# A change to a kernel

A Trainium2 kernel in raw Bass for eight cores. Each change is traced through the code before it is run; then its result is given, and at the end why.

## The inputs

From the reference program:

~~~python
kernel_name = 'mk_adaln_d1_jaxref_1024_ee6137'
def setup_inputs(seed: int = 0):
    np.random.seed(seed)
    _w = jnp.asarray
    def _L0_attn_setup():
        import math
        import jax, jax.numpy as jnp
        import numpy as np
        EMB = 1024
        HEADS = 16
        HEAD_DIM = EMB // HEADS
        def _srms_norm(x, eps=1e-12):
            dtype = x.dtype
            xf = x.astype(jnp.float32)
            scale = 1.0 / math.sqrt(x.shape[-1])
            n = jnp.linalg.norm(xf * scale, axis=-1, keepdims=True)
            return (xf / jnp.maximum(n, eps)).astype(dtype)
        key = jax.random.key(seed)
        ks = jax.random.split(key, 6)
        b, l = (4, 4096)
        x = jax.random.normal(ks[0], (b, l, EMB), dtype=jnp.float32)
        std = math.sqrt(2.0 / (EMB + EMB))
        Wq = jax.random.normal(ks[1], (EMB, EMB), dtype=jnp.float32) * std
        Wk = jax.random.normal(ks[2], (EMB, EMB), dtype=jnp.float32) * std
        Wv = jax.random.normal(ks[3], (EMB, EMB), dtype=jnp.float32) * std
        Wu = jax.random.normal(ks[4], (EMB, EMB), dtype=jnp.float32) * std
        Wo = jax.random.normal(ks[5], (EMB, EMB), dtype=jnp.float32) * std
        return {'x': x, 'Wq': Wq, 'Wk': Wk, 'Wv': Wv, 'Wu': Wu, 'Wo': Wo}
    _L0_attn_in = _L0_attn_setup()
    def _L0_ffn_setup():
        import jax, jax.numpy as jnp
        import numpy as np
        QMAX = 127.0
        EPS = 1e-08
        def _quantize_per_token(x):
            amax = jnp.clip(jnp.max(jnp.abs(x), axis=-1, keepdims=True), EPS, None)
            scale = amax / QMAX
            x_q = jnp.clip(jnp.round(x / scale), -128, 127)
            return (x_q, scale)
        def _quantize_per_channel(w):
            amax = jnp.clip(jnp.max(jnp.abs(w), axis=-1, keepdims=True), EPS, None)
            scale = amax / QMAX
            w_q = jnp.clip(jnp.round(w / scale), -128, 127)
            return (w_q, scale)
        key = jax.random.key(seed)
        k1, k2, k3 = jax.random.split(key, 3)
        B, S, DIN, DOUT = (8, 4096, 1024, 1024)
        x = jax.random.normal(k1, (B, S, DIN), dtype=jnp.float32)
        weight = jax.random.normal(k2, (DOUT, DIN), dtype=jnp.float32) * 0.02
        bias = jax.random.normal(k3, (DOUT,), dtype=jnp.float32)
        return {'x': x, 'weight': weight, 'bias': bias}
    _L0_ffn_in = _L0_ffn_setup()
    _L0_c = _w((lambda *s: np.random.randn(*s).astype(np.float32) * 0.05)(8, 1024))
    _L0_wmod = _w((lambda *s: np.random.randn(*s).astype(np.float32) * 0.05)(1024, 6 * 1024) * (1024 ** -0.5))
    _d = {
        "L0_attn_x": _L0_attn_in["x"],
        "L0_attn_Wq": _L0_attn_in["Wq"],
        "L0_attn_Wk": _L0_attn_in["Wk"],
        "L0_attn_Wv": _L0_attn_in["Wv"],
        "L0_attn_Wu": _L0_attn_in["Wu"],
        "L0_attn_Wo": _L0_attn_in["Wo"],
        "L0_ffn_weight": _L0_ffn_in["weight"],
        "L0_ffn_bias": _L0_ffn_in["bias"],
        "L0_c": _L0_c,
        "L0_wmod": _L0_wmod,
    }
    _x0 = _d["L0_attn_x"]
    _d["L0_attn_x"] = jax.random.normal(jax.random.fold_in(jax.random.key(seed), 1), (8, 2048, 1024), dtype=_x0.dtype)
    del _x0
    return _d
~~~

## The kernel

This version passes the check below.

~~~python
import math
import numpy as np
import concourse.bass as bass
import concourse.mybir as mybir
from concourse.bass_utils import run_bass_kernel_spmd
F32 = mybir.dt.float32
BF16 = mybir.dt.bfloat16
F16 = mybir.dt.float16
AF = mybir.ActivationFunctionType
ALU = mybir.AluOpType
AX = mybir.AxisListType.X
D = 1024
T = 2048
NT = 4
NG = 16
NC = 8
HALF = 1536.0
UP = 1024.0
XR = 5
SR = 3
class Queue:
    def __init__(self, nc, name):
        self.sem = nc.alloc_semaphore("s_" + name)
        self.items = []
        self.n = 0
    def do(self, fn, *after, inc=True):
        self.items.append(([t for t in after if t is not None], fn, self.sem if inc else None, 1))
        if inc:
            self.n += 1
        return (self.sem, self.n)
    def dma(self, slot, out, in_, *after, add=False):
        slot.n += 16
        how = {"accum_op": ALU.add} if add else {}
        self.items.append(([t for t in after if t is not None],
                           lambda e: e.dma_start(out=out, in_=in_, **how), slot.sem, 16))
        return (slot.sem, slot.n)
    def emit(self, eng):
        seen = {}
        for after, fn, sem, step in self.items:
            need = {}
            for s, v in after:
                if v > need.get(s.name, (s, 0))[1]:
                    need[s.name] = (s, v)
            for s, v in need.values():
                if v > seen.get(s.name, 0):
                    eng.wait_ge(s, v)
                    seen[s.name] = v
            if fn is None:
                continue
            ins = fn(eng)
            if sem is not None:
                ins.then_inc(sem, step)
class Slot:
    def __init__(self, nc, name):
        self.sem = nc.alloc_semaphore("d_" + name)
        self.n = 0
def build_nc():
    nc = bass.Bass("TRN2", target_bir_lowering=False,
                   detect_race_conditions=False)
    def dram(name, shape, dt=F32, kind="ExternalInput"):
        return nc.dram_tensor(name, shape, dt, kind=kind)
    d_x = dram("x_tm", [T, D])
    d_w = {w: dram(w, [128, 2, NC, 512]) for w in ("wv", "wq", "wu")}
    d_w["wk"] = dram("wk", [128, NC, D])
    d_wo = dram("wo", [128, NC, D])
    d_fw = dram("ffn_w", [128, NC, D])
    d_fb = dram("ffn_b", [128, NC])
    d_cr = dram("c_row", [1, D])
    d_wa = dram("wmod_a", [128, NC, 2 * D])
    d_wb = dram("wmod_b", [128, 4, NC, D])
    d_rows = dram("rows", [6, D], kind="Internal")
    d_idb = dram("ident_bf", [128, 128], BF16)
    d_idh = dram("ident_h", [128, 128], F16)
    d_blk = dram("blocks_bf", [128, 128], BF16)
    d_out = dram("out_tm", [T, D], kind="ExternalOutput")
    BASE, CAP = 17440, 229368
    size = {F32: 4, BF16: 2, F16: 2}
    cur = [BASE]
    def sb(name, shape, dt=F32, at=None):
        nbytes = int(np.prod(shape[1:])) * size[dt]
        off = cur[0] if at is None else at
        if at is None:
            cur[0] = off + ((nbytes + 31) // 32) * 32
        assert off + nbytes <= CAP, f"SBUF overflow: {name} {off + nbytes - CAP}"
        return nc.alloc_sbuf_tensor_at(name, list(shape), dt, offset=off)
    h1_at = cur[0]
    h1 = sb("h1", [128, NT, NC, 512], BF16)
    wk_at = cur[0]
    wk = sb("wk_s", [128, NC, D], BF16)
    wv_at = cur[0]
    wv = sb("wv_s", [128, 2, NC, 512], BF16)
    wq_at = cur[0]
    wq = sb("wq_s", [128, 2, NC, 512], BF16)
    wu = sb("wu_s", [128, 2, NC, 512], BF16)
    wo = sb("wo_s", [128, NC, D], BF16)
    stage_at = cur[0]
    stage = [sb(f"stage{j}", [128, 2048]) for j in range(SR)]
    silr = sb("silr", [128, D])
    row_g = sb("row_g", [128, D])
    row_cb = sb("row_cb", [128, D])
    row_sb = sb("row_sb", [128, D])
    row_gbb = sb("row_gbb", [128, D])
    xr = [sb(f"xr{j}", [128, D]) for j in range(XR)]
    tmp_at = cur[0]
    xh = [sb(f"xh{j}", [128, D], BF16) for j in range(4)]
    kT = [sb(f"kT{j}", [128, D], BF16) for j in range(4)]
    vT = [sb(f"vT{j}", [128, D], BF16) for j in range(4)]
    tmp_end = cur[0]
    wa = [sb(f"wa{j}", [128, 2048], at=wq_at + 8192 * j) for j in range(NC)]
    xe = {g: sb(f"xe{g}", [128, D], at=h1_at + 16384 + 4096 * (g - 5)) for g in (5, 6, 7)}
    kT1 = [sb(f"kT1{j}", [128, D], BF16, at=h1_at + 24576 + 2048 * j) for j in range(4)]
    c_row = sb("c_row", [1, D], at=tmp_at)
    id_b = sb("id_b", [128, 128], BF16)
    id_h = sb("id_h", [128, 128], F16)
    blk = sb("blk", [128, 128], BF16)
    bias_c = sb("bias_c", [128, NC])
    on_f = sb("on_f", [1, 128])
    mod_c = [sb(f"mod_c{v}", [128, NC]) for v in range(4)]
    id_f = sb("id_f", [128, 128])
    ws_t = sb("ws_t", [NC, 128])
    warm = sb("warm", [128, 1])
    sgn_c = sb("sgn_c", [128, NC])
    abs_c = sb("abs_c", [128, NC])
    gbb_c = sb("gbb_c", [128, NC])
    sa_c = sb("sa_c", [128, NC])
    ca_c = sb("ca_c", [128, NC])
    ca1 = sb("ca1", [128, NC])
    ws_c = sb("ws_c", [128, NC])
    wm_c = sb("wm_c", [128, NC])
    wr_c = sb("wr_c", [128, NC])
    cst = sb("cst", [128, 4])
    halfc, nhalf, mhalf, upc = (cst[:, j:j + 1] for j in range(4))
    bn6 = [sb(f"bn6_{j}", [128, 12]) for j in range(4)]
    mv = [sb(f"mv{j}", [128, 2]) for j in range(4)]
    rt = [sb(f"rt{j}", [128, 1]) for j in range(4)]
    nmr = [sb(f"nmr{j}", [128, 1]) for j in range(4)]
    b6 = [sb(f"b6_{j}", [128, 12]) for j in range(2)]
    m2 = [sb(f"m2_{j}", [128, 2]) for j in range(2)]
    s2 = [sb(f"s2_{j}", [128, 2]) for j in range(2)]
    sq = [sb(f"sq_{j}", [128, 1]) for j in range(2)]
    nm = [sb(f"nm_{j}", [128, 1]) for j in range(2)]
    ve = [sb(f"ve{j}", [128, 1]) for j in range(2)]
    r2 = [sb(f"r2_{j}", [128, 1]) for j in range(2)]
    am = [sb(f"am{j}", [128, 1]) for j in range(2)]
    xs = [sb(f"xs{j}", [128, 1]) for j in range(4)]
    rs = [sb(f"rs{j}", [128, 1]) for j in range(2)]
    kv_bd = sb("kv_bd", [128, NC, 128], BF16)
    fq = sb("fq", [128, NC, D], BF16, at=wk_at)
    q_s = sb("q_s", [128, NC, 512], BF16, at=wv_at)
    u_s = [sb("u_s0", [128, NC, 512], BF16, at=wv_at + 8192),
           sb("u_s1", [128, NC, 512], BF16, at=tmp_at + 8192)]
    wi = [sb(f"wi{j}", [128, D], F16, at=tmp_at + 2048 * j) for j in range(8)]
    xq = [sb(f"xq{j}", [128, D], F16, at=stage_at + 16384 + 2048 * j) for j in range(2)]
    xqT = [sb(f"xqT{j}", [128, NC, 128], BF16, at=stage_at + 20480 + 2048 * j) for j in range(2)]
    osq = [sb(f"osq{j}", [128, 512], BF16, at=tmp_at + 16384 + 1024 * j) for j in range(2)]
    rn = [sb(f"rn{j}", [128, 512], F32, at=tmp_at + 18432 + 2048 * j) for j in range(2)]
    scr = sb("scr", [128, D], BF16, at=tmp_at + 22528)
    assert tmp_at + 24576 <= tmp_end
    h2 = [sb(f"h2_{j}", [128, D], F32, at=stage_at + 4096 * j) for j in range(4)]
    pb = [nc.alloc_psum_tensor(f"pb{i}", [128, 512], F32) for i in range(8)]
    def bank16(i, dt=BF16):
        return pb[i][:].bitcast(dt)
    PE, DVE, ACT, POOL, SP = (Queue(nc, n) for n in ("pe", "dve", "act", "pool", "sp"))
    sl_x = {POOL: [Slot(nc, f"x{j}") for j in range(XR)],
            SP: [Slot(nc, f"xb{j}") for j in range(XR)]}
    sl_f = [Slot(nc, f"fill{j}") for j in range(NT)]
    sl_o = [Slot(nc, f"o{j}") for j in range(XR)]
    sl_y = [Slot(nc, f"y{j}") for j in range(4)]
    sl_z = [Slot(nc, f"z{j}") for j in range(2)]
    sl_s = [Slot(nc, f"st{j}") for j in range(SR)]
    sl_a = [Slot(nc, f"a{j}") for j in range(NC)]
    sl_w = {(w, hf): Slot(nc, f"{w}{hf}") for w in ("wv", "wq", "wu") for hf in range(2)}
    sl_e = {g: Slot(nc, f"xe{g}") for g in (5, 6, 7)}
    sl_k8 = [Slot(nc, f"wk{dc}") for dc in range(NC)]
    sl_c = Slot(nc, "const")
    sl_r = Slot(nc, "crow")
    sl_p = [Slot(nc, f"put{k}") for k in range(6)]
    sl_g = [Slot(nc, f"get{k}") for k in range(6)]
    x_tok = {}
    x_free = {}
    def xbuf(g):
        return xe[g] if g in xe else xr[g % XR]
    def x_prev(g):
        return g - 2 * XR if g - XR in xe else g - XR
    def load_x(q, key, g, after):
        s = key % XR
        if key in xe:
            x_tok[key] = q.dma(sl_e[key], xe[key][:], bass.AP(d_x, g * 128 * D, [[D, 128], [1, D]]), *after)
            return
        x_tok[key] = q.dma(sl_x[q][s], xr[s][:],
                           bass.AP(d_x, g * 128 * D, [[D, 128], [1, D]]), *after)
    w_tok = {}
    def load_wk(dc):
        w_tok["wk", dc] = POOL.dma(sl_k8[dc], wk[:, dc], bass.AP(d_w["wk"], dc * D, [[NC * D, 128], [1, D]]))
    def load_w(w, dst, hf, *after):
        w_tok[w, hf] = POOL.dma(sl_w[w, hf], dst[:, hf],
                                bass.AP(d_w[w], hf * NC * 512,
                                        [[2 * NC * 512, 128], [512, NC], [1, 512]]), *after)
    st_tok = {}
    st_free = {}
    wa_free = {}
    stream = ([(d_wb, (v * NC + 2 * c) * D, 4 * NC * D) for v in range(3) for c in range(4)]
              + [(d_wo, 2 * c * D, NC * D) for c in range(4)]
              + [(d_wb, (3 * NC + 2 * c) * D, 4 * NC * D) for c in range(4)]
              + [(d_fw, 2 * c * D, NC * D) for c in range(4)])
    AT = {"ga": 0, "sb": 4, "cb": 8, "wo": 12, "gb": 16, "ffn": 20}
    def load_stage(n, *after):
        if n < len(stream):
            src, off, row = stream[n]
            st_tok[n] = SP.dma(sl_s[n % SR], stage[n % SR][:], bass.AP(src, off, [[row, 128], [1, 2048]]),
                               st_free.get(n - SR), wa_free[NC - 1], *after)
    def staged(n, t):
        st_free[n] = t
        load_stage(n + SR)
    t_cr = SP.dma(sl_r, c_row[:], d_cr.ap())
    wa_tok = {}
    first = {0: (0, 1), 1: (2, 3), 2: (4, 5), 3: (6,), 4: (7,)}
    for dc in range(NC):
        for g in first.get(dc, ()):
            load_x(SP, g, g, ())
        wa_tok[dc] = SP.dma(sl_a[dc], wa[dc][:],
                            bass.AP(d_wa, dc * 2 * D, [[NC * 2 * D, 128], [1, 2048]]))
        if dc == 0:
            SP.dma(sl_c, id_b[:], d_idb.ap())
            SP.dma(sl_c, id_h[:], d_idh.ap())
            SP.dma(sl_c, blk[:], d_blk.ap())
            t_const = SP.dma(sl_c, bias_c[:], d_fb.ap())
    t_ones = DVE.do(lambda e: e.memset(on_f[:], 1.0))
    t_half = DVE.do(lambda e: e.memset(halfc, HALF))
    t_half = DVE.do(lambda e: e.memset(nhalf, -HALF))
    t_up = DVE.do(lambda e: e.memset(upc, math.log(UP)))
    t_mh = DVE.do(lambda e: e.memset(mhalf, -0.5))
    t_kvz = DVE.do(lambda e: e.memset(kv_bd[:], 0.0))
    for hf in range(2):
        t = PE.do(lambda e, hf=hf: e.matmul(pb[4 + hf][:], on_f[0:1, :], c_row[:, 512 * hf:512 * hf + 512],
                                            start=True, stop=True), t_cr, t_ones)
        t_silr = ACT.do(lambda e, hf=hf: e.activation(out=silr[:, 512 * hf:512 * hf + 512], in_=pb[4 + hf][:],
                                                      func=AF.Silu), t)
    xh_tok = {}
    tp_tok = {}
    ev_tok = {}
    mod_tok = {}
    nm_tok = {}
    def stats(g):
        j = g % 4
        x = xbuf(g)
        for hf in range(2):
            t = DVE.do(lambda e, hf=hf: e.bn_stats(
                out=bn6[j][:, 6 * hf:6 * hf + 6], in_=x[:, 512 * hf:512 * hf + 512]), x_tok[g])
        t = DVE.do(lambda e: e.bn_aggr(out=mv[j][:], in_=bn6[j][:]), t, nm_tok.get(g - 4))
        t = POOL.do(lambda e: e.tensor_scalar(out=rt[j][:], in0=mv[j][:, 1:2], scalar1=1e-5, scalar2=None,
                                              op0=ALU.add), t, xh_tok.get(g - 4))
        t = POOL.do(lambda e: e.tensor_tensor(out=rt[j][:], in0=rt[j][:], in1=mhalf, op=ALU.pow), t, t_mh)
        nm_tok[g] = POOL.do(lambda e: e.tensor_scalar(
            out=nmr[j][:], in0=mv[j][:, 0:1], scalar1=rt[j][:, 0:1], scalar2=-1.0,
            op0=ALU.mult, op1=ALU.mult), t)
    def xhat(g):
        i, j = divmod(g, 4)
        x = xbuf(g)
        xh_tok[g] = x_free[g] = ACT.do(lambda e: e.activation(
            out=xh[j][:], in_=x[:], func=AF.Identity, scale=rt[j][:, 0:1], bias=nmr[j][:, 0:1]),
            nm_tok[g], tp_tok.get((i - 1, 3)), t_silr if g < 2 else None)
    def transp(i, c):
        bank = bank16(2 + c % 2)
        for d in range(2):
            dc = 2 * c + d
            for j in range(4):
                tp = PE.do(lambda e, d=d, dc=dc, j=j: e.transpose(
                    out=bank[:, 512 * d + 128 * j:512 * d + 128 * j + 128],
                    in_=xh[j][:, 128 * dc:128 * dc + 128], identity=id_b[:]),
                    xh_tok[4 * i + j], t_const,
                    ev_tok.get((i, 2 * c - 3)) if c >= 2 else ev_tok.get((i - 1, 2 * c + 5)),
                    inc=(d == 1 and j == 3))
        tp_tok[i, c] = tp
        if i == 0:
            t = ACT.do(lambda e: e.copy(
                out=h1[:, i, 2 * c:2 * c + 2],
                in_=bank.rearrange("p (c o) -> p c o", c=2)), tp)
            ev_tok[i, 2 * c] = ev_tok[i, 2 * c + 1] = t
            return
        for d in range(2):
            dc = 2 * c + d
            if i == 1 and c % 2:
                ev_tok[i, dc] = DVE.do(lambda e, d=d, dc=dc: e.tensor_scalar(
                    out=h1[:, i, dc], in0=bank[:, 512 * d:512 * d + 512], scalar1=ca1[:, dc:dc + 1],
                    scalar2=sa_c[:, dc:dc + 1], op0=ALU.mult, op1=ALU.add), tp, mod_tok[dc])
                continue
            ev_tok[i, dc] = ACT.do(lambda e, d=d, dc=dc: e.activation(
                out=h1[:, i, dc], in_=bank[:, 512 * d:512 * d + 512], func=AF.Identity,
                scale=ca1[:, dc:dc + 1], bias=sa_c[:, dc:dc + 1]), tp, mod_tok[dc],
                kv_tok.get((1, 3)) if i == 3 else None)
    ring = {"banks": [4, 5, 6], "n": 0, "free": {}}
    def take():
        b = ring["banks"][ring["n"] % len(ring["banks"])]
        ring["n"] += 1
        return b, ring["free"].get(b)
    def mm8(lhs, rhs, bank, *after, each=None):
        for dc in range(NC):
            t = PE.do(lambda e, dc=dc: e.matmul(pb[bank][:], lhs(dc), rhs(dc),
                                                start=(dc == 0), stop=(dc == NC - 1)),
                      *after, each(dc) if each else None, inc=(dc == NC - 1))
        return t
    b7 = [None]
    k_tok, v_tok, kv_tok = {}, {}, {}
    kp_tok, vp_tok = {}, {}
    def kbuf(i, j):
        return kT1[j] if i == 1 else kT[j]
    def kproj(i, hf, j):
        b, free = take()
        t = kp_tok[i] = mm8(lambda dc: h1[:, i, dc, 128 * j:128 * j + 128], lambda dc: wk[:, dc, 512 * hf:512 * hf + 512],
                            b, free, w_tok["wk", NC - 1], each=lambda dc: ev_tok[i, dc])
        k_tok[i, j] = ring["free"][b] = ACT.do(lambda e: e.activation(
            out=kbuf(i, j)[:, 512 * hf:512 * hf + 512], in_=pb[b][:], func=AF.Relu, scale=0.125),
            t, kv_tok.get((0 if i == 2 else i - 1, j)) if i != 1 else None)
    k_free, k_last = {}, {}
    k_six = list(zip((4, 5, 6, 0, 1, 7), [(hf, j) for hf in range(2) for j in range(4)]))
    def k_step(dc):
        for b, (hf, j) in k_six:
            k_last[b] = PE.do(lambda e, b=b, hf=hf, j=j: e.matmul(
                pb[b][:], h1[:, 0, dc, 128 * j:128 * j + 128], wk[:, dc, 512 * hf:512 * hf + 512],
                start=(dc == 0), stop=(dc == NC - 1)),
                ev_tok[0, dc], w_tok["wk", dc], t_silr, inc=(dc == NC - 1))
        if dc < NC - 1:
            return
        for b, (hf, j) in k_six:
            k_tok[0, j] = k_free[b] = ACT.do(lambda e, b=b, hf=hf, j=j: e.activation(
                out=kT[j][:, 512 * hf:512 * hf + 512], in_=pb[b][:], func=AF.Relu, scale=0.125), k_last[b])
        for b in ring["banks"]:
            ring["free"][b] = k_free[b]
        b7[0] = k_free[7]
    def vproj(i, hf, j):
        b, free = take()
        t = vp_tok[i] = mm8(lambda dc: h1[:, i, dc, 128 * j:128 * j + 128], lambda dc: wv[:, hf, dc],
                            b, free, w_tok["wv", hf])
        v_tok[i, j] = ring["free"][b] = ACT.do(lambda e: e.copy(
            out=vT[j][:, 512 * hf:512 * hf + 512], in_=pb[b][:]), t, kv_tok.get((i - 1, j)))
    def kvprod(i, j):
        for p in range(NC):
            t = PE.do(lambda e, p=p: e.matmul(
                pb[p // 4][:, 128 * (p % 4):128 * (p % 4) + 128],
                kbuf(i, j)[:, 128 * p:128 * p + 128], vT[j][:, 128 * p:128 * p + 128],
                start=(i == 0 and j == 0 and p % 4 == 0),
                stop=(i == NT - 1 and j == 3 and p % 4 == 3)),
                k_tok[i, j], v_tok[i, j], k_free[0], k_free[1], inc=(p == NC - 1))
        kv_tok[i, j] = t
    row_tok, col_tok = {}, {}
    fold_tok = [None]
    put_tok = {}
    def mod_piece(v, c):
        n = AT[("ga", "sb", "cb", "gb")[v]] + c
        s = stage[n % SR]
        for d in range(2):
            col_tok[v] = DVE.do(lambda e, d=d: e.scalar_tensor_tensor(
                out=s[:, D * d:D * d + D], in0=s[:, D * d:D * d + D], scalar=1.0, in1=silr[:],
                op0=ALU.mult, op1=ALU.mult, accum_out=mod_c[v][:, 2 * c + d:2 * c + d + 1]),
                st_tok[n], t_silr)
        staged(n, col_tok[v])
    def put(k, col, *after):
        put_tok[k] = POOL.dma(sl_p[k], bass.AP(d_rows, k * D, [[NC, 128], [1, NC]]), col[:], *after)
    def get(k, row, *after):
        row_tok[k] = POOL.dma(sl_g[k], row[:], bass.AP(d_rows, k * D, [[0, 128], [1, D]]),
                              put_tok[k], *after)
    def mod_fin(v):
        m = mod_c[v]
        t = col_tok[v]
        if v == 2:
            t = DVE.do(lambda e: e.tensor_scalar_add(out=m[:], in0=m[:], scalar1=1.0), t)
        elif v != 1:
            t1 = DVE.do(lambda e: e.tensor_scalar(out=sgn_c[:], in0=m[:], scalar1=0.0, scalar2=2.0,
                                                  op0=ALU.is_ge, op1=ALU.mult), t)
            t = DVE.do(lambda e: e.scalar_tensor_tensor(out=abs_c[:], in0=sgn_c[:], scalar=1.0, in1=m[:],
                                                        op0=ALU.subtract, op1=ALU.mult), t1)
            t = DVE.do(lambda e: e.tensor_scalar_max(out=abs_c[:], in0=abs_c[:], scalar1=0.25), t)
            t = DVE.do(lambda e: e.scalar_tensor_tensor(out=m[:], in0=sgn_c[:], scalar=1.0, in1=abs_c[:],
                                                        op0=ALU.subtract, op1=ALU.mult), t)
        if v == 3:
            t = DVE.do(lambda e: e.tensor_tensor(out=gbb_c[:], in0=m[:], in1=bias_c[:], op=ALU.mult),
                       t, t_const)
        col_tok[v] = t
    def row(v, dst, *after):
        put(v, mod_c[v], col_tok[v])
        get(v, dst, *after)
    def wo_piece(c):
        n = AT["wo"] + c
        s = stage[n % SR]
        for d in range(2):
            t = DVE.do(lambda e, d=d: e.tensor_tensor(
                out=wo[:, 2 * c + d], in0=s[:, 1024 * d:1024 * d + 1024], in1=row_g[:], op=ALU.mult),
                st_tok[n], row_tok[0])
        fold_tok[0] = t
        staged(n, t)
    fw_tok, wi_free, fq_tok = {}, {}, {}
    def ffn_quant(ec):
        c, d = divmod(ec, 2)
        n = AT["ffn"] + c
        w = stage[n % SR][:, 1024 * d:1024 * d + 1024]
        t = DVE.do(lambda e: e.tensor_reduce(
            out=wm_c[:, ec:ec + 1], in_=w, axis=AX, op=ALU.max, apply_absolute_value=True), st_tok[n])
        t = DVE.do(lambda e: e.tensor_scalar(
            out=ws_c[:, ec:ec + 1], in0=wm_c[:, ec:ec + 1], scalar1=1e-8, scalar2=1.0 / 127.0,
            op0=ALU.max, op1=ALU.mult), t)
        t = DVE.do(lambda e: e.reciprocal(out=wr_c[:, ec:ec + 1], in_=ws_c[:, ec:ec + 1]), t)
        fw_tok[ec] = DVE.do(lambda e: e.tensor_scalar(
            out=wi[ec][:], in0=w, scalar1=wr_c[:, ec:ec + 1], scalar2=HALF,
            op0=ALU.mult, op1=ALU.add), t, tp_tok[NT - 1, 3],
            kv_tok[NT - 1, 3] if ec > 3 else None)
        if d:
            staged(n, fw_tok[ec])
    def ffn_transp(ec):
        bank = bank16(7, F16)
        for ic in range(NC):
            tp = PE.do(lambda e, ic=ic: e.transpose(
                out=bank[:, 128 * ic:128 * ic + 128], in_=wi[ec][:, 128 * ic:128 * ic + 128],
                identity=id_h[:]), fw_tok[ec], b7[0], t_const, inc=(ic == NC - 1))
        wi_free[ec] = tp
        b7[0] = fq_tok[ec] = ACT.do(lambda e: e.activation(
            out=fq[:, :, 128 * ec:128 * ec + 128],
            in_=bank.rearrange("p (c o) -> p c o", c=NC), func=AF.Identity, bias=nhalf),
            tp, t_half, kp_tok[NT - 1])
    def wa_sum(dc):
        for col, k in ((ca_c, 0), (sa_c, 1)):
            t = DVE.do(lambda e, col=col, k=k: e.scalar_tensor_tensor(
                out=wa[dc][:, D * k:D * k + D], in0=wa[dc][:, D * k:D * k + D], scalar=1.0, in1=silr[:],
                op0=ALU.mult, op1=ALU.mult, accum_out=col[:, dc:dc + 1]), wa_tok[dc], t_silr)
        wa_free[dc] = t
        mod_tok[dc] = DVE.do(lambda e: e.tensor_scalar_add(
            out=ca1[:, dc:dc + 1], in0=ca_c[:, dc:dc + 1], scalar1=1.0), t)
    def scale(dc):
        ev_tok[0, dc] = DVE.do(lambda e: e.tensor_scalar(
            out=h1[:, 0, dc], in0=h1[:, 0, dc], scalar1=ca1[:, dc:dc + 1], scalar2=sa_c[:, dc:dc + 1],
            op0=ALU.mult, op1=ALU.add), ev_tok[0, dc], mod_tok[dc])
    eight = [(hf, j) for hf in range(2) for j in range(4)]
    scaled = 0
    for dc in range(NC):
        for g in first.get(dc, ()):
            stats(g)
            xhat(g)
            load_wk(g)
        if dc == 1:
            for c in range(4):
                transp(0, c)
        wa_sum(dc)
        while 0 < dc >= scaled:
            scale(scaled)
            k_step(scaled)
            scaled += 1
        if dc > 3:
            transp(1, dc - 4)
    t_idf = DVE.do(lambda e: e.tensor_copy(out=id_f[:], in_=id_b[:]), t_const)
    def more_x(g):
        load_x(POOL, g, g, (x_free[x_prev(g)],))
    load_w("wv", wv, 0, wa_tok[6])
    for g in (8, 9):
        more_x(g)
    load_w("wv", wv, 1)
    for g in (10, 11, 12):
        more_x(g)
    for n in range(SR):
        load_stage(n, w_tok["wv", 0])
    def piece(v, c):
        mod_piece(v, c)
        if c == 3:
            mod_fin(v)
    mods = [lambda v=v, c=c: piece(v, c) for v in range(4) for c in range(4)]
    mods[12:12] = [lambda c=c: wo_piece(c) for c in range(4)]
    def mod():
        if mods:
            mods.pop(0)()
    for hf, j in eight[6:]:
        kproj(0, hf, j)
    for n, (hf, j) in enumerate(eight):
        kproj(1, hf, j)
        if n > 3:
            stats(4 + n)
    for n, (hf, j) in enumerate(eight):
        vproj(0, hf, j)
        if 1 < n < 6:
            xhat(6 + n)
            if n < 5:
                more_x(11 + n)
        mod()
        if n >= 5:
            kvprod(0, n - 5)
    for n, (hf, j) in enumerate(eight):
        vproj(1, hf, j)
        if n == 0:
            kvprod(0, 3)
        if n >= 5:
            kvprod(1, n - 5)
        if n < 4:
            transp(2, n)
            stats(12 + n)
        if n == 3:
            row(0, row_g)
        mod()
    load_w("wq", wq, 0, wa_free[NC - 1])
    row(1, row_sb)
    load_w("wq", wq, 1)
    row(2, row_cb)
    for h in range(2):
        load_w("wu", wu, h)
    for n, (hf, j) in enumerate(eight):
        kproj(2, hf, j)
        if n == 0:
            kvprod(1, 3)
        if n < 4:
            mod()
        else:
            xhat(8 + n)
    row(3, row_g, fold_tok[0])
    put(4, gbb_c, col_tok[3])
    get(4, row_gbb)
    for n, (hf, j) in enumerate(eight):
        vproj(2, hf, j)
        if n >= 5:
            kvprod(2, n - 5)
        if 1 < n < 6:
            transp(3, n - 2)
    for n, (hf, j) in enumerate(eight):
        kproj(3, hf, j)
        if n == 0:
            kvprod(2, 3)
    for n, (hf, j) in enumerate(eight):
        vproj(3, hf, j)
        if n >= 5:
            kvprod(3, n - 5)
    def load_ln():
        ACT.do(lambda e: e.activation(out=warm[:], in_=halfc, func=AF.Ln), t_half)
    load_ln()
    u_tok, q_tok, ou_tok, o_tok = {}, {}, {}, {}
    w_done, f_done = {}, {}
    o_free, s_free = {}, {}
    osq_tok, ln_tok, rn_tok, ot_tok, s_tok = {}, {}, {}, {}, {}
    t_kv = [None]
    x_t, u_bank = {}, {}
    def qproj(i, ec):
        b, free = take()
        t = mm8(lambda dc: wq[:, ec // 4, dc, 128 * (ec % 4):128 * (ec % 4) + 128],
                lambda dc: h1[:, i, dc], b, free, w_tok["wq", ec // 4])
        if i == 0 and ec > 1:
            q_tok[i, ec] = ring["free"][b] = DVE.do(lambda e: e.tensor_scalar(
                out=q_s[:, ec], in0=pb[b][:], scalar1=0.0, scalar2=0.125, op0=ALU.max, op1=ALU.mult),
                t, vp_tok[NT - 1])
            return
        q_tok[i, ec] = ring["free"][b] = ACT.do(lambda e: e.activation(
            out=q_s[:, ec], in_=pb[b][:], func=AF.Relu, scale=0.125), t, vp_tok[NT - 1],
            ou_tok.get((i - 1, ec)))
    def uproj(i, ec):
        b, free = take()
        t = mm8(lambda dc: wu[:, ec // 4, dc, 128 * (ec % 4):128 * (ec % 4) + 128],
                lambda dc: h1[:, i, dc], b, free, w_tok["wu", ec // 4])
        u_bank[i, ec] = b, t
    def usilu(i, ec):
        b, t = u_bank[i, ec]
        u_tok[i, ec] = ring["free"][b] = ACT.do(lambda e: e.activation(
            out=u_s[i % 2][:, ec], in_=pb[b][:], func=AF.Silu), t, vp_tok[NT - 1], kv_tok[NT - 1, 3],
            w_done.get(4 * (i - 2) + 3), wi_free[NC - 1] if i else None)
        ou_tok[i, ec] = DVE.do(lambda e: e.tensor_tensor(
            out=u_s[i % 2][:, ec], in0=q_s[:, ec], in1=u_s[i % 2][:, ec], op=ALU.mult),
            ot_tok[8 * i + ec], u_tok[i, ec])
    def ohead(i, p):
        b = p % 2
        n = 8 * i + p
        o_tok[i, p] = PE.do(lambda e: e.matmul(pb[b][:], kv_bd[:, p], q_s[:, p], start=True, stop=True),
                            q_tok[i, p], t_kv[0], o_free.get(b))
        osq_tok[n] = ACT.do(lambda e: e.activation(out=osq[n % 2][:], in_=pb[b][:], func=AF.Square,
                                                   scale=UP),
                            o_tok[i, p], s_tok.get(n - 2), kv_tok[NT - 1, 3])
    def shead(i, p):
        b = p % 2
        n = 8 * i + p
        s_tok[n] = PE.do(lambda e: e.matmul(pb[2][:], blk[:], osq[n % 2][:], start=True, stop=True),
                         osq_tok[n], ln_tok.get(n - 1), t_const, ev_tok[NT - 1, 7])
        ln_tok[n] = t = ACT.do(lambda e: e.activation(
            out=rn[n % 2][:], in_=pb[2][:], func=AF.Ln, scale=1.0 / 64.0),
            s_tok[n], ot_tok.get(n - 2))
        rn_tok[n] = ACT.do(lambda e: e.activation(
            out=rn[n % 2][:], in_=rn[n % 2][:], func=AF.Exp, scale=-0.5, bias=upc), t, t_up)
        ot_tok[n] = o_free[b] = DVE.do(lambda e: e.scalar_tensor_tensor(
            out=q_s[:, p], in0=rn[n % 2][:], scalar=1e12, in1=pb[b][:],
            op0=ALU.min, op1=ALU.mult), rn_tok[n], o_tok[i, p])
    def last_head(i):
        shead(i, 7)
        usilu(i, 0)
    def xunit(i, n):
        if n < 8:
            qproj(i, n)
            if n > 1:
                shead(i, n - 2)
            if n:
                ohead(i, n - 1)
        else:
            uproj(i, n - 8)
            if n == 8:
                shead(i, 6)
                ohead(i, 7)
                if i == 0:
                    last_head(0)
            else:
                usilu(i, n - 8)
    xq_tok, xqT_tok, y_tok, t_tok = {}, {}, {}, {}
    h_tok, hb_tok, r_tok, am_tok, x_p, sq_tok = {}, {}, {}, {}, {}, {}
    acts = {}
    def wproj(g, hf, act=False):
        i, j = divmod(g, 4)
        x = xr[(NG + g) % XR]
        a = g % 2
        acts[g] = act
        b, free = take()
        t = mm8(lambda dc: u_s[i % 2][:, dc, 128 * j:128 * j + 128],
                lambda dc: wo[:, dc, 512 * hf:512 * hf + 512], b, free, ou_tok[i, 7], fold_tok[0])
        w_done[g] = t
        sl = slice(512 * hf, 512 * hf + 512)
        if act:
            x_t[g, hf] = ring["free"][b] = DVE.do(lambda e: e.scalar_tensor_tensor(
                out=x[:, sl], in0=pb[b][:], scalar=1.0, in1=x[:, sl], op0=ALU.mult, op1=ALU.add,
                accum_out=s2[a][:, hf:hf + 1]), t, x_tok[NG + g])
        else:
            x_t[g, hf] = ring["free"][b] = DVE.do(lambda e: e.tensor_tensor(
                out=x[:, sl], in0=pb[b][:], in1=x[:, sl], op=ALU.add), t, x_tok[NG + g])
    def norm1(g):
        x = xr[(NG + g) % XR]
        a = g % 2
        if acts[g]:
            t = DVE.do(lambda e: e.tensor_scalar(
                out=nm[a][:], in0=s2[a][:, 0:1], scalar1=s2[a][:, 1:2], scalar2=-1.0 / D,
                op0=ALU.add, op1=ALU.mult), x_t[g, 0], x_t[g, 1])
            sq_tok[g] = ACT.do(lambda e: e.activation(
                out=scr[:], in_=x[:], func=AF.Square, bias=nm[a][:, 0:1], accum_out=sq[a][:]),
                t, kv_tok[NT - 1, 3])
            tv, var, k = sq_tok[g], sq[a], 1.0 / D
            mean, op = nm[a], ALU.add
        else:
            for hf in range(2):
                t = DVE.do(lambda e, hf=hf: e.bn_stats(out=b6[a][:, 6 * hf:6 * hf + 6],
                                                      in_=x[:, 512 * hf:512 * hf + 512]), x_t[g, hf])
            t = DVE.do(lambda e: e.bn_aggr(out=m2[a][:], in_=b6[a][:]), t)
            tv, var, k = t, m2[a][:, 1:2], 1.0
            mean, op = m2[a], ALU.subtract
        tv = POOL.do(lambda e: e.tensor_scalar(out=ve[a][:], in0=var[:, 0:1], scalar1=k, scalar2=1e-5,
                                               op0=ALU.mult, op1=ALU.add), tv)
        r_tok[g] = POOL.do(lambda e: e.tensor_tensor(out=r2[a][:], in0=ve[a][:], in1=mhalf,
                                                     op=ALU.pow), tv, t_mh, hb_tok.get(g - 2))
        h_tok[g] = DVE.do(lambda e: e.scalar_tensor_tensor(
            out=h2[g % 4][:], in0=x[:], scalar=mean[:, 0:1], in1=row_cb[:], op0=op, op1=ALU.mult),
            row_tok[2], y_out.get(g - 4), t, fw_tok[7])
    def norm2(g):
        a = g % 2
        h = h2[g % 4]
        t = hb_tok[g] = DVE.do(lambda e: e.scalar_tensor_tensor(
            out=h[:], in0=h[:], scalar=r2[a][:, 0:1], in1=row_sb[:],
            op0=ALU.mult, op1=ALU.add), h_tok[g], r_tok[g], row_tok[1])
        t = DVE.do(lambda e: e.tensor_reduce(out=am[a][:], in_=h[:], axis=AX, op=ALU.max,
                                             apply_absolute_value=True), t)
        t = DVE.do(lambda e: e.tensor_scalar(out=xs[g % 4][:], in0=am[a][:], scalar1=1e-8,
                                             scalar2=1.0 / 127.0, op0=ALU.max, op1=ALU.mult),
                   t, y_tok.get(g - 4))
        am_tok[g] = DVE.do(lambda e: e.reciprocal(out=rs[a][:], in_=xs[g % 4][:]),
                           t, xq_tok.get(g - 2))
    def quant(g):
        a = g % 2
        xq_tok[g] = ACT.do(lambda e: e.activation(
            out=xq[a][:], in_=h2[g % 4][:], func=AF.Identity, scale=rs[a][:, 0:1], bias=halfc),
            am_tok[g], t_half, t_tok.get(g - 2), fw_tok[NC - 1])
    def tquant(g):
        a = g % 2
        bank = bank16(7, F16)
        for ic in range(NC):
            tp = PE.do(lambda e, ic=ic: e.transpose(
                out=bank[:, 128 * ic:128 * ic + 128], in_=xq[a][:, 128 * ic:128 * ic + 128],
                identity=id_h[:]), xq_tok[g], b7[0], inc=(ic == NC - 1))
        t_tok[g] = tp
        b7[0] = xqT_tok[g] = ACT.do(lambda e: e.activation(
            out=xqT[a][:], in_=bank.rearrange("p (c o) -> p c o", c=NC), func=AF.Identity,
            bias=nhalf), tp, f_done.get(g - 2), fw_tok[NC - 1])
    def fproj(g, hf):
        key = NG + g
        x = xr[key % XR]
        a = g % 2
        b, free = take()
        sl = slice(512 * hf, 512 * hf + 512)
        t = mm8(lambda ic: xqT[a][:, ic], lambda ic: fq[:, ic, sl], b, free, xqT_tok[g], fq_tok[7])
        f_done[g] = t
        y_tok[g] = ring["free"][b] = DVE.do(lambda e: e.scalar_tensor_tensor(
            out=h2[g % 4][:, sl], in0=pb[b][:], scalar=xs[g % 4][:, 0:1], in1=row_g[:, sl],
            op0=ALU.mult, op1=ALU.mult), t, row_tok["gws"])
        if g == NG - 1:
            t = DVE.do(lambda e: e.tensor_tensor(out=x[:, sl], in0=x[:, sl], in1=h2[g % 4][:, sl],
                                                 op=ALU.add), y_tok[g], xg_tok[0])
            y_out[g, hf] = SP.dma(sl_z[hf], out_half(g, hf), x[:, sl], t, fill_tok[g // 4])
        elif hf:
            y_out[g] = POOL.dma(sl_y[g % 4], out_rows(g), h2[g % 4][:], y_tok[g], x_out[g], add=True)
    y_out, x_out, fill_tok = {}, {}, {}
    xg_tok = [None]
    def out_rows(g):
        return bass.AP(d_out, g * 128 * D, [[D, 128], [1, D]])
    def out_half(g, hf):
        return bass.AP(d_out, g * 128 * D + 512 * hf, [[D, 128], [1, 512]])
    def fill():
        for i in range(NT):
            fill_tok[i] = SP.dma(sl_f[i], bass.AP(d_out, i * 512 * D, [[D, 128], [128 * D, 4], [1, D]]),
                                 bass.AP(row_gbb, 0, [[D, 128], [0, 4], [1, D]]), row_tok[4])
    def residual(g):
        key = NG + g
        if g == NG - 1:
            xg_tok[0] = DVE.do(lambda e: e.tensor_tensor(
                out=xr[key % XR][:], in0=xr[key % XR][:], in1=row_gbb[:], op=ALU.add),
                h_tok[g], sq_tok[g], row_tok[4])
            return
        x_out[g] = POOL.dma(sl_o[key % XR], out_rows(g), xr[key % XR][:], x_t[g, 0], x_t[g, 1],
                            fill_tok[g // 4], add=True)
        if g + XR < NG:
            load_x(SP, key + XR, g + XR, (x_out[g], h_tok[g], sq_tok.get(g)))
    kvprod(NT - 1, 3)
    for b in range(2):
        for s in range(2):
            src = bass.AP(pb[b], 64 * s * 512 + 64 * s, [[512, 64], [128, 4], [1, 64]])
            t_kv[0] = ACT.do(lambda e, b=b, s=s, src=src: e.copy(
                out=kv_bd[64 * s:64 * s + 64, 4 * b:4 * b + 4, 64 * s:64 * s + 64], in_=src),
                kv_tok[NT - 1, 3], t_kvz)
    o_free[0] = o_free[1] = t_kv[0]
    ring["banks"] = [4, 5, 6, 3]
    ring["n"] = 0
    ring["free"][3] = ev_tok[NT - 1, 7]
    for g in range(XR):
        load_x(SP, NG + g, g, (x_free.get(NG + g - XR),))
    def last_row():
        t = PE.do(lambda e: e.matmul(pb[7][0:NC, 0:128], ws_c[:], id_f[:], start=True, stop=True),
                  fw_tok[NC - 1], t_idf, b7[0])
        b7[0] = t = DVE.do(lambda e: e.tensor_copy(out=ws_t[:], in_=pb[7][0:NC, 0:128]), t)
        put_tok[5] = POOL.dma(sl_p[5], bass.AP(d_rows, 5 * D, [[128, NC], [1, 128]]), ws_t[:], t)
        get(5, silr, col_tok[3])
    def gws():
        row_tok["gws"] = DVE.do(lambda e: e.tensor_tensor(out=row_g[:], in0=row_g[:], in1=silr[:],
                                                          op=ALU.mult), row_tok[3], row_tok[5])
    for n in range(16):
        xunit(0, n)
        if 5 < n < 14:
            ffn_quant(n - 6)
        if n > 8:
            ffn_transp(n - 9)
    load_ln()
    fill()
    for g in range(NG):
        i, j = divmod(g, 4)
        act = j >= 2 or i == NT - 1
        if i + 1 < NT:
            xunit(i + 1, 4 * j)
            if g:
                quant(g - 1)
            else:
                ffn_transp(NC - 1)
            wproj(g, 0, act)
            if j == 2:
                last_head(i + 1)
            xunit(i + 1, 4 * j + 1)
            wproj(g, 1, act)
            norm1(g)
            if g == 0:
                last_row()
            xunit(i + 1, 4 * j + 2)
            if g:
                tquant(g - 1)
            if g > 1:
                fproj(g - 2, 0)
            norm2(g)
            xunit(i + 1, 4 * j + 3)
            if j == 3 and i + 2 < NT:
                load_ln()
            if g > 1:
                fproj(g - 2, 1)
            residual(g)
            if g == 1:
                gws()
            continue
        if j == 0:
            quant(g - 1)
        wproj(g, 0, act)
        wproj(g, 1, act)
        norm1(g)
        fproj(g - 2, 0)
        norm2(g)
        tquant(g - 1)
        fproj(g - 2, 1)
        quant(g)
        residual(g)
    fproj(NG - 2, 0)
    tquant(NG - 1)
    fproj(NG - 2, 1)
    for hf in range(2):
        fproj(NG - 1, hf)
    SP.do(None, *y_out.values(), inc=False)
    with nc.Block() as block:
        @block.sync
        def _(eng):
            SP.emit(eng)
        @block.gpsimd
        def _(eng):
            POOL.emit(eng)
        @block.vector
        def _(eng):
            DVE.emit(eng)
        @block.scalar
        def _(eng):
            ACT.emit(eng)
        @block.tensor
        def _(eng):
            PE.emit(eng)
    return nc
def _layout(w):
    return np.ascontiguousarray(w.T.reshape(8, 128, 2, 512).transpose(1, 2, 0, 3))
def kernel(L0_attn_x, L0_attn_Wq, L0_attn_Wk, L0_attn_Wv, L0_attn_Wu,
           L0_attn_Wo, L0_ffn_weight, L0_ffn_bias, L0_c, L0_wmod):
    import ml_dtypes
    bf = ml_dtypes.bfloat16
    x = np.ascontiguousarray(np.asarray(L0_attn_x, dtype=np.float32))
    wmod = np.asarray(L0_wmod, np.float32).reshape(8, 128, 6, 1024)
    shared = {
        "wq": _layout(np.asarray(L0_attn_Wq, np.float32)),
        "wk": np.ascontiguousarray(
            np.asarray(L0_attn_Wk, np.float32).T.reshape(8, 128, 1024).transpose(1, 0, 2)),
        "wv": _layout(np.asarray(L0_attn_Wv, np.float32)),
        "wu": _layout(np.asarray(L0_attn_Wu, np.float32)),
        "wo": np.ascontiguousarray(
            np.asarray(L0_attn_Wo, np.float32).T.reshape(8, 128, 1024).transpose(1, 0, 2)),
        "ffn_w": np.ascontiguousarray(
            np.asarray(L0_ffn_weight, np.float32).reshape(8, 128, 1024).transpose(1, 0, 2)),
        "ffn_b": np.ascontiguousarray(np.asarray(L0_ffn_bias, np.float32).reshape(128, 8)),
        "wmod_a": np.ascontiguousarray(
            wmod.reshape(1024, 6, 8, 128)[:, [1, 0]].transpose(3, 2, 1, 0)).reshape(128, 8, 2048),
        "wmod_b": np.ascontiguousarray(
            wmod.reshape(1024, 6, 128, 8)[:, 2:].transpose(2, 1, 3, 0)),
        "ident_bf": np.eye(128).astype(bf),
        "ident_h": np.eye(128).astype(np.float16),
        "blocks_bf": np.kron(np.eye(2), np.ones((64, 64))).astype(bf),
    }
    carr = np.asarray(L0_c, np.float32)
    in_maps = []
    for b in range(8):
        m = dict(shared)
        m["x_tm"] = np.ascontiguousarray(x[b])
        m["c_row"] = np.ascontiguousarray(carr[b:b + 1])
        in_maps.append(m)
    nc = build_nc()
    res = run_bass_kernel_spmd(nc, in_maps, core_ids=list(range(8)))
    return np.stack([np.asarray(res.results[b]["out_tm"]) for b in range(8)])
~~~

## The check

Each version is built for the chip and then run in the instruction-level simulator with its race detector on. The run must end, and the outputs must be finite and agree with the reference within bounds. A version can fail by a data race, a semaphore race, a deadlock, NaN or inf, wrong values, a read of memory that it has not written, or a refusal by the build. The simulator fills memory that was never written with NaN and refuses most reads of bytes that still belong to an earlier tile. The race detector takes semaphore waits and drains, with what follows from them, as order. Queue order serves between TensorE's matmuls and transposes, except in the row-tile case below; on another engine it does not order a compute instruction's write after an earlier compute instruction's read, whatever the distance. It also counts as data races, when nothing orders them, two engines on one PSUM bank and 32-partition quadrant, reads included; two matmuls from different row tiles of one tiling mode into one bank and quadrant; and two Pool instructions in which different Q7 cores both read or both write the same 16 partitions, the cores being counted from each operand's start partition. A wait on an engine's compute instruction covers its earlier compute instructions. Most reads of SBUF or PSUM bytes last written under another tensor's name are refused, padding included.

## Change 1, to the kernel above

~~~diff
--- before.py
+++ after.py
@@ -166,9 +166,9 @@
     sl_f = [Slot(nc, f"fill{j}") for j in range(NT)]
     sl_o = [Slot(nc, f"o{j}") for j in range(XR)]
     sl_y = [Slot(nc, f"y{j}") for j in range(4)]
-    sl_z = [Slot(nc, f"z{j}") for j in range(2)]
+    sl_z = [Slot(nc, f"z{j}") for j in range(3)]
     sl_s = [Slot(nc, f"st{j}") for j in range(SR)]
-    sl_a = [Slot(nc, f"a{j}") for j in range(NC)]
+    sl_a = [Slot(nc, f"a{j}") for j in range(2 * NC)]
     sl_w = {(w, hf): Slot(nc, f"{w}{hf}") for w in ("wv", "wq", "wu") for hf in range(2)}
     sl_e = {g: Slot(nc, f"xe{g}") for g in (5, 6, 7)}
     sl_k8 = [Slot(nc, f"wk{dc}") for dc in range(NC)]
@@ -218,8 +218,9 @@
     for dc in range(NC):
         for g in first.get(dc, ()):
             load_x(SP, g, g, ())
-        wa_tok[dc] = SP.dma(sl_a[dc], wa[dc][:],
-                            bass.AP(d_wa, dc * 2 * D, [[NC * 2 * D, 128], [1, 2048]]))
+        for k in range(2):
+            wa_tok[dc, k] = SP.dma(sl_a[2 * dc + k], wa[dc][:, D * k:D * k + D],
+                                   bass.AP(d_wa, (2 * dc + k) * D, [[NC * 2 * D, 128], [1, D]]))
         if dc == 0:
             SP.dma(sl_c, id_b[:], d_idb.ap())
             SP.dma(sl_c, id_h[:], d_idh.ap())
@@ -280,7 +281,7 @@
             return
         for d in range(2):
             dc = 2 * c + d
-            if i == 1 and c % 2:
+            if i == 1 and c == 3:
                 ev_tok[i, dc] = DVE.do(lambda e, d=d, dc=dc: e.tensor_scalar(
                     out=h1[:, i, dc], in0=bank[:, 512 * d:512 * d + 512], scalar1=ca1[:, dc:dc + 1],
                     scalar2=sa_c[:, dc:dc + 1], op0=ALU.mult, op1=ALU.add), tp, mod_tok[dc])
@@ -421,7 +422,7 @@
         for col, k in ((ca_c, 0), (sa_c, 1)):
             t = DVE.do(lambda e, col=col, k=k: e.scalar_tensor_tensor(
                 out=wa[dc][:, D * k:D * k + D], in0=wa[dc][:, D * k:D * k + D], scalar=1.0, in1=silr[:],
-                op0=ALU.mult, op1=ALU.mult, accum_out=col[:, dc:dc + 1]), wa_tok[dc], t_silr)
+                op0=ALU.mult, op1=ALU.mult, accum_out=col[:, dc:dc + 1]), wa_tok[dc, k], t_silr)
         wa_free[dc] = t
         mod_tok[dc] = DVE.do(lambda e: e.tensor_scalar_add(
             out=ca1[:, dc:dc + 1], in0=ca_c[:, dc:dc + 1], scalar1=1.0), t)
@@ -449,7 +450,7 @@
     t_idf = DVE.do(lambda e: e.tensor_copy(out=id_f[:], in_=id_b[:]), t_const)
     def more_x(g):
         load_x(POOL, g, g, (x_free[x_prev(g)],))
-    load_w("wv", wv, 0, wa_tok[6])
+    load_w("wv", wv, 0, wa_tok[6, 1])
     for g in (8, 9):
         more_x(g)
     load_w("wv", wv, 1)
@@ -659,43 +660,59 @@
                            t, xq_tok.get(g - 2))
     def quant(g):
         a = g % 2
-        xq_tok[g] = ACT.do(lambda e: e.activation(
-            out=xq[a][:], in_=h2[g % 4][:], func=AF.Identity, scale=rs[a][:, 0:1], bias=halfc),
-            am_tok[g], t_half, t_tok.get(g - 2), fw_tok[NC - 1])
+        n = 2 if g == NG - 1 else 1
+        for k in range(n):
+            sl = slice(D // n * k, D // n * (k + 1))
+            xq_tok[g] = xq_tok[g, k] = ACT.do(lambda e, sl=sl: e.activation(
+                out=xq[a][:, sl], in_=h2[g % 4][:, sl], func=AF.Identity, scale=rs[a][:, 0:1], bias=halfc),
+                am_tok[g], t_half, t_tok.get(g - 2), fw_tok[NC - 1])
     def tquant(g):
         a = g % 2
-        bank = bank16(7, F16)
+        n = 2 if g == NG - 1 else 1
+        banks = [bank16(7, F16), bank16(0, F16)]
+        free = [b7[0], o_free[0]]
+        m = NC // n
+        t_part = {}
         for ic in range(NC):
-            tp = PE.do(lambda e, ic=ic: e.transpose(
-                out=bank[:, 128 * ic:128 * ic + 128], in_=xq[a][:, 128 * ic:128 * ic + 128],
-                identity=id_h[:]), xq_tok[g], b7[0], inc=(ic == NC - 1))
-        t_tok[g] = tp
-        b7[0] = xqT_tok[g] = ACT.do(lambda e: e.activation(
-            out=xqT[a][:], in_=bank.rearrange("p (c o) -> p c o", c=NC), func=AF.Identity,
-            bias=nhalf), tp, f_done.get(g - 2), fw_tok[NC - 1])
+            t_part[ic // m] = PE.do(lambda e, ic=ic: e.transpose(
+                out=banks[ic // m][:, 128 * ic:128 * ic + 128], in_=xq[a][:, 128 * ic:128 * ic + 128],
+                identity=id_h[:]), xq_tok[g, ic // m], free[ic // m], inc=(ic % m == m - 1))
+        t_tok[g] = t_part[n - 1]
+        for k in range(n):
+            t = ACT.do(lambda e, k=k: e.activation(
+                out=xqT[a][:, m * k:m * k + m],
+                in_=banks[k][:, D // n * k:D // n * (k + 1)].rearrange("p (c o) -> p c o", c=m),
+                func=AF.Identity, bias=nhalf), t_part[k], f_done.get(g - 2), fw_tok[NC - 1])
+            for ic in range(m * k, m * k + m):
+                xqT_tok[g, ic] = t
+        b7[0] = t
     def fproj(g, hf):
         key = NG + g
         x = xr[key % XR]
         a = g % 2
-        b, free = take()
-        sl = slice(512 * hf, 512 * hf + 512)
-        t = mm8(lambda ic: xqT[a][:, ic], lambda ic: fq[:, ic, sl], b, free, xqT_tok[g], fq_tok[7])
-        f_done[g] = t
-        y_tok[g] = ring["free"][b] = DVE.do(lambda e: e.scalar_tensor_tensor(
-            out=h2[g % 4][:, sl], in0=pb[b][:], scalar=xs[g % 4][:, 0:1], in1=row_g[:, sl],
-            op0=ALU.mult, op1=ALU.mult), t, row_tok["gws"])
-        if g == NG - 1:
-            t = DVE.do(lambda e: e.tensor_tensor(out=x[:, sl], in0=x[:, sl], in1=h2[g % 4][:, sl],
-                                                 op=ALU.add), y_tok[g], xg_tok[0])
-            y_out[g, hf] = SP.dma(sl_z[hf], out_half(g, hf), x[:, sl], t, fill_tok[g // 4])
-        elif hf:
-            y_out[g] = POOL.dma(sl_y[g % 4], out_rows(g), h2[g % 4][:], y_tok[g], x_out[g], add=True)
+        for c0, c1 in ((512, 768), (768, 1024)) if (g, hf) == (NG - 1, 1) else ((512 * hf, 512 * hf + 512),):
+            b, free = take()
+            sl = slice(c0, c1)
+            ps = pb[b][:, 0:c1 - c0]
+            for ic in range(NC):
+                t = PE.do(lambda e, ic=ic, sl=sl, ps=ps: e.matmul(
+                    ps, xqT[a][:, ic], fq[:, ic, sl], start=(ic == 0), stop=(ic == NC - 1)),
+                    free, xqT_tok[g, ic], fq_tok[7], inc=(ic == NC - 1))
+            f_done[g] = t
+            y_tok[g] = ring["free"][b] = DVE.do(lambda e, sl=sl, ps=ps: e.scalar_tensor_tensor(
+                out=h2[g % 4][:, sl], in0=ps, scalar=xs[g % 4][:, 0:1], in1=row_g[:, sl],
+                op0=ALU.mult, op1=ALU.mult), t, row_tok["gws"])
+            if g == NG - 1:
+                t = DVE.do(lambda e, sl=sl: e.tensor_tensor(out=x[:, sl], in0=x[:, sl], in1=h2[g % 4][:, sl],
+                                                            op=ALU.add), y_tok[g], xg_tok[0])
+                y_out[g, c0] = SP.dma(sl_z[c0 // 256 - hf], bass.AP(d_out, g * 128 * D + c0, [[D, 128], [1, c1 - c0]]),
+                                      x[:, sl], t, fill_tok[g // 4])
+            elif hf:
+                y_out[g] = POOL.dma(sl_y[g % 4], out_rows(g), h2[g % 4][:], y_tok[g], x_out[g], add=True)
     y_out, x_out, fill_tok = {}, {}, {}
     xg_tok = [None]
     def out_rows(g):
         return bass.AP(d_out, g * 128 * D, [[D, 128], [1, D]])
-    def out_half(g, hf):
-        return bass.AP(d_out, g * 128 * D + 512 * hf, [[D, 128], [1, 512]])
     def fill():
         for i in range(NT):
             fill_tok[i] = SP.dma(sl_f[i], bass.AP(d_out, i * 512 * D, [[D, 128], [128 * D, 4], [1, D]]),
@@ -784,9 +801,9 @@
         fproj(g - 2, 1)
         quant(g)
         residual(g)
-    fproj(NG - 2, 0)
+    for hf in range(2):
+        fproj(NG - 2, hf)
     tquant(NG - 1)
-    fproj(NG - 2, 1)
     for hf in range(2):
         fproj(NG - 1, hf)
     SP.do(None, *y_out.values(), inc=False)
~~~

### Trace

1. The diff, hunk by hunk.
 - Slots: `sl_z` grows from 2 to 3, `sl_a` from 8 to 16 semaphores.
 - `wa` loads: each [128, 2048] load becomes two [128, 1024] loads with tokens `wa_tok[dc, k]`.
 - `transp`: for i=1, the evacuation of c=1 moves from DVE to ACT. Banks 2 and 3, `h1[:, 1, 2:4]`.
 - `wa_sum`: waits on `wa_tok[dc, k]`.
 - `load_w("wv", wv, 0, ...)`: waits on `wa_tok[6, 1]`.
 - `quant`: for g=15, two halves of `xq[1]`.
 - `tquant`: for g=15, transposes go four to bank 7 and four to bank 0, with two evacuations into `xqT[1]`.
 - `fproj`: own matmul loop with per-ic tokens. (15, 1) is cut into columns 512:768 and 768:1024, and there are three output DMAs.
 - `out_half` removed.
 - Tail: both `fproj(14, hf)` come before `tquant(15)`.

2. Semaphores. Total: 5 queues, 10 x, 4 fill, 5 o, 4 y, 3 z, 3 st, 16 a, 6 w, 3 xe, 8 wk, 1 const, 1 crow, 6 put, 6 get = 81. The Trainium skill's overview gives 256 per NeuronCore. Index of `sl_z[c0 // 256 - hf]`: (0, hf 0) gives 0; (512, hf 1) gives 2-1 = 1; (768, hf 1) gives 3-1 = 2. Each is used once, so each wait is for 16 on its own slot.
 `sl_a[2 * dc + k]` runs 0..15, each also used once, so no two DMAs in flight share a count. Closed.

3. The `wa` loads. Offset `(2 * dc + k) * D` with row step 16·1024: dc=0 gives 0 and 1024; dc=3 gives 6144 and 7168; dc=7 gives 14336 and 15360. The last ends at 16384, the row's end. The old offset was `dc * 2 * D`, the same bytes. The destination `wa[dc][:, D * k:D * k + D]` is what `wa_sum` reads and writes in place for that k.
 Could DVE's k=0 pass touch bytes that the k=1 DMA is still writing? Its slice is 0:1024 only, so the ranges are disjoint.
 Does anything rely on `wa_free[dc]` meaning both halves landed? It is the token of the k=1 DVE instruction, after the k=0 one on DVE, and each waited for its own DMA. `wa_free[7]` therefore covers all sixteen loads before stage or `wq` overwrite them.
 `wa_tok` is read in only two places, both updated. `wv` starts at `wv_at`, below `wq_at` where `wa0` begins, so the `wa_tok[6, 1]` wait only paces the load. Closed.

4. `transp(1, 1)`, called at dc=5. PE writes bank 3, waiting `ev_tok.get((0, 7))`, the ACT copy out of `transp(0, 3)`, since dc=7 has not been scaled yet. ACT then runs two activations, d=0 and d=1, waiting `tp` and `mod_tok[2]`, `mod_tok[3]`. Those DVE tokens come from `wa_sum(2)` and `wa_sum(3)`, issued earlier, so no cycle. `mod_tok[dc]` is the last DVE instruction of its column, covering `ca1` and `sa_c`.
 Next user of bank 3: `transp(1, 3)` waits `ev_tok[1, 3]`, now the second ACT token, which also covers d=0. It is evacuated by DVE, since c == 3, after PE's `tp`. Then `transp(2, 1)` waits `ev_tok[1, 7]`, DVE. Bank 2: `transp(1, 2)` waits `ev_tok[1, 1]`; `transp(2, 0)` waits `ev_tok[1, 5]`. Readers of `h1[:, 1]`: `kproj(1)` waits `each=lambda dc: ev_tok[i, dc]` for all eight. `h1[:, 1]` occupies bytes 8192..16383, below `xe` at 16384. Nothing loses a wait.

5. `quant`. For g<15, n=1 and `sl` is 0:1024, with `xq_tok[g, 0]` and `xq_tok[g]` equal. For g=15: 0:512 then 512:1024, both waiting `am_tok[15]` and `t_tok[13]`. `t_tok[g] = t_part[n - 1]` is the last transpose that read `xq[1]` for g=13. The `sl=sl` default binds each trip. Closed.

6. `tquant`, g=1..14: n=1, m=8, `ic // 8` is 0 and the increment falls at ic=7. `free[0]` is `b7[0]` as before. `o_free[0]` is evaluated but not waited on; the key exists from `o_free[0] = o_free[1] = t_kv[0]`.
 g=15: m=4. ic 0..3 write bank 7 f16 columns 0..511 with `xq_tok[15, 0]`, increment at ic=3. ic 4..7 write bank 0 columns 512..1023 (bytes 1024..2047 of 2048) with `xq_tok[15, 1]`, increment at ic=7. `t_part[0]` is last assigned at ic=3, the incrementing instruction, so its value is right.

7. Is bank 0 free then? Its users after the kv copies are `ohead` for even p. The last is i=3, p=6, n=30: PE writes, ACT reads for `osq`, DVE reads in `ot_tok[30]`, which sets `o_free[0]`. The DVE instruction waits `rn_tok[30]`, an ACT token after `osq_tok[30]`, so waiting `o_free[0]` covers both readers. p=7 uses bank 1. `xunit(3, ...)` ends during g=11, so the dictionary holds this token when `tquant(15)` is traced.
 While ACT reads bank 7 after `t_part[0]`, PE may still write bank 0: different banks. While PE later runs matmuls, take() hands out only 4, 5, 6, 3. The 2-byte transpose pairs words exactly at unit step and even length from a 4-byte boundary, as the Trainium skill's PSUM page requires. ACT reads bank 0 only at columns 512..1023, all just written; the name is still `pb0`.

8. `xqT[1]` evacuations: out `[128, 4, 128]`, in `[128, 4·128]` rearranged with c=4; shapes match. Both wait `f_done[13]`, set last by `fproj(13, 1)` in trip g=15, before `tquant(15)` is traced. `xqT_tok[15, 0..3]` is the first token and 4..7 the second. `xqT_tok[g]` without ic is no longer read.

9. `fproj`. Ordinary trip g=5, hf=1: one range 512:1024, `ps` is all 512 columns, start at ic=0, stop at ic=7, as `mm8` did. Each matmul waits `free`, its `xqT_tok` and `fq_tok[7]`.
 (15, 1): two takes, two banks, `ps` 256 columns each and `fq` slices 256 wide. Is a bank taken before it is free? `ring["free"][b]` is updated to each consuming DVE token, and all `usilu` tokens are long set.
 `h2[3]` is written by DVE while `quant(15)` may still read it? The hf=0 group's `t` is its ic=7 matmul, which waited `xqT_tok[15, 7]`, hence `t_part[1]`, hence `xq_tok[15, 1]`. Both quant halves are finished. The lambdas bind `sl` and `ps`.

10. Output. DRAM offsets 15·128·1024 plus 0, 512, 768, widths 512, 256, 256: disjoint and complete. Each DMA waits its DVE add and `fill_tok[3]`. The add waits `y_tok[15]` and `xg_tok[0]`, set in `residual(15)`. The y_out keys are integers or pairs, so no collision; `SP.do(None, *y_out.values())` waits all. `out_half` has no other caller.

11. Tail order. `fproj(14, 0)` and `fproj(14, 1)` need `xqT_tok[14, *]`, issued in trip 15. Their DVE work needs only PE. ACT's `quant(15)` precedes in ACT order and waits on `am_tok[15]`, already queued on DVE. PE then reaches `tquant(15)`. Every wait points to an earlier-traced instruction, so no cycle can form.

12. Weighing. No fault was found. The riskiest new access is the transpose into bank 0 at g=15, closed by `free = [b7[0], o_free[0]]` with `o_free[0]` equal to `ot_tok[30]`. The next riskiest, the early overwrite of `h2[3]`, is closed by the ic=7 wait of the hf=0 group. Arithmetic is unchanged, so the values should agree. The forecast is a pass.

Verdict before the run: it passes the check (chance of passing: 95 in 100).

### Result

The version passed the check. It also gave the right result on a Trainium2 chip.

## Why change 1 passed

A near version failed with a data race:

~~~text
PsumBankConflict: PSUM bank conflict (core 0): PE WRITE(pb7) and the earlier Activation READ(pb7) both use PSUM bank 7, partitions 0-31, and nothing orders them: the earlier instruction is Activation instruction #321 and engine PE is only synchronized with Activation instructions through #320.
Prior Instruction I-2131 : ACT Activation out=[dt.bfloat16@xqT1_166_set:[[1024, 128], [1, 512]]] in=[dt.float16@pb7_set:[[1024, 128], [1, 512]], dt.float32@cst_111_set+1:[[4, 128], [1, 1]], 1, 0] func=ActivationFunctionType.Identity  update:S[s_act]++1
[cut]
~~~

From that version to this one:

~~~diff
--- before.py
+++ after.py
@@ -669,17 +669,18 @@
     def tquant(g):
         a = g % 2
-        bank = bank16(7, F16)
         n = 2 if g == NG - 1 else 1
+        banks = [bank16(7, F16), bank16(0, F16)]
+        free = [b7[0], o_free[0]]
         m = NC // n
         t_part = {}
         for ic in range(NC):
             t_part[ic // m] = PE.do(lambda e, ic=ic: e.transpose(
-                out=bank[:, 128 * ic:128 * ic + 128], in_=xq[a][:, 128 * ic:128 * ic + 128],
-                identity=id_h[:]), xq_tok[g, ic // m], b7[0], inc=(ic % m == m - 1))
+                out=banks[ic // m][:, 128 * ic:128 * ic + 128], in_=xq[a][:, 128 * ic:128 * ic + 128],
+                identity=id_h[:]), xq_tok[g, ic // m], free[ic // m], inc=(ic % m == m - 1))
         t_tok[g] = t_part[n - 1]
         for k in range(n):
             t = ACT.do(lambda e, k=k: e.activation(
                 out=xqT[a][:, m * k:m * k + m],
-                in_=bank[:, D // n * k:D // n * (k + 1)].rearrange("p (c o) -> p c o", c=m),
+                in_=banks[k][:, D // n * k:D // n * (k + 1)].rearrange("p (c o) -> p c o", c=m),
                 func=AF.Identity, bias=nhalf), t_part[k], f_done.get(g - 2), fw_tok[NC - 1])
             for ic in range(m * k, m * k + m):
~~~

The easiest place to break is the split `tquant(15)`. ACT may evacuate the first four transposes once `t_part[0]` is met, while PE still issues the other four. This holds because `banks = [bank16(7, F16), bank16(0, F16)]` puts the halves in different PSUM banks, and `free = [b7[0], o_free[0]]` gates bank 0 on its last readers: `o_free[0]` is `ot_tok[30]`, a DVE instruction that waits on `rn_tok[30]`, which follows the ACT read `osq_tok[30]`.

The near version had one `bank` for both halves. Its message names the ACT evacuation into `xqT1` reading `pb7`, 512 float16 columns, so the half-width evacuation; neither operand carries an offset, so it is the one for `k=0`. The only PE writes to `pb7` left after it are the second-half transposes, which waited only on `xq_tok[g, ic // m]` and the older `b7[0]`. Disjoint columns did not help. The Trainium skill's PSUM page decides this: any two engines on one bank and 32-partition quadrant at the same time collide, whatever the address, and the chip raises `PSUM_COLLISION`. No chip run of the near version is shown.

For g below 15, n is 1, so one bank and one evacuation remain, and the next `tquant` waits on it through `b7[0]`.

The trace in hindsight. The forecast was right. Step 7 decided it: "while PE may still write bank 0: different banks" is the separation whose lack broke the near version, and it traced `o_free[0]` back to n=30 and both readers of bank 0. Step 6 had already set out the column split. Recounted: 81 semaphores, `wa` offsets up to 15360 with row end 16384, bytes 1024..2047 of bank 0, and `f_done[13]` set in trip 15 all agree with the code. Step 1 has one slip: the moved c=1 evacuation reads bank 3 alone, not "Banks 2 and 3", as step 4 has it. Step 6 leaves out `tquant(0)`, which takes the same n=1 path. No step rested on left-out lines or a guess. The result settles the simulator's view of the early `h2[3]` overwrite and the moved `transp(1, 1)` evacuation; the chip run gave the right result too.

To carry over. When one PSUM evacuation is split so that another engine reads the first part while PE still writes the second, check that the parts lie in different banks or quadrants, not merely in different columns. Then check that the newly borrowed bank is gated on all of its last readers.
